# Embedding gathers, pairwise bilinear field interactions, then a three-layer MLP

A Trainium2 kernel in raw Bass, and a series of changes to it. Each change is traced through the code, then its result is given.

The batch is cut into six tiles of 128 to 512 rows, and TensorE, ScalarE and VectorE walk one shared list, `PLAN`, of couple copies, 124 interaction steps per tile, group sums and MLP stages. GpSimd gathers embedding rows into eight slots; TensorE transposes them and multiplies them by pair kernels into three rotating `y_banks`; ScalarE copies transposed couples into `xt`; VectorE multiplies each step's product by its partner fields into `prod`. TensorE then sums each group of `prod` into one of two accumulators, ScalarE copies each finished chunk of at most 32 steps into `h_in`, and `mlp1` to `mlp3` run on that tile while the next one, if any, is under way. A group's sum stands one group late in `PLAN`, so the last sum of a tile falls after the first group of the next tile; the final tile's last sum follows its own last step. Counting semaphores such as `y_full`, `y_read`, `summed` and `acc_read` order every hand-over.

## The inputs

The reference program's inputs, by name, type and shape:

~~~text
dense_ctx: float32 [2048, 16]
ids: int32 [2048, 32]
tbl_0: float32 [1000, 64]
tbl_1: float32 [125000, 64]
tbl_2: float32 [1250, 64]
tbl_3: float32 [12500, 64]
tbl_4: float32 [12500, 64]
tbl_5: float32 [1250, 64]
tbl_6: float32 [1000, 64]
tbl_7: float32 [1000, 64]
tbl_8: float32 [12500, 64]
tbl_9: float32 [12500, 64]
tbl_10: float32 [125000, 64]
tbl_11: float32 [12500, 64]
tbl_12: float32 [125000, 64]
tbl_13: float32 [12500, 64]
tbl_14: float32 [1250, 64]
tbl_15: float32 [1000, 64]
tbl_16: float32 [1250, 64]
tbl_17: float32 [1250, 64]
tbl_18: float32 [12500, 64]
tbl_19: float32 [1000, 64]
tbl_20: float32 [12500, 64]
tbl_21: float32 [1000, 64]
tbl_22: float32 [1000, 64]
tbl_23: float32 [1000, 64]
tbl_24: float32 [1000, 64]
tbl_25: float32 [1000, 64]
tbl_26: float32 [1250, 64]
tbl_27: float32 [1250, 64]
tbl_28: float32 [1000, 64]
tbl_29: float32 [1000, 64]
tbl_30: float32 [1000, 64]
tbl_31: float32 [1000, 64]
W_top1: float32 [544, 512]
b_top1: float32 [512]
W_top2: float32 [512, 256]
b_top2: float32 [256]
W_top3: float32 [256, 1]
L0_rec_kernels: float32 [496, 64, 64]
~~~

## The kernel

This version passes the check below.

~~~python
import concourse.bass as bass
from concourse import mybir
from contextlib import ExitStack
P = 128
BATCH, FIELDS, DIM = 2048, 32, 64
DENSE = 16
N1, N2 = 512, 256
COUPLES = FIELDS // 2
TILE = 512
WIDTHS = [128, 128, 256, 512, 512, 512]
TILES = len(WIDTHS)
GATHER_SLOTS = 8
XT_SLOTS = 20
FIRST_EXTRA = XT_SLOTS
EXTRAS = 4
Y_SLOTS = 3
GROUP_SLOTS = [4] * TILES
PROD_SLOTS = 8
SETS = COUPLES // 4
QUADRANTS = 4
STRIPS = 16
J1, J2 = N1 // P, N2 // P
K_CHUNKS = [2, 4, 8, 8, 8, 8, 8, 8, 8, 8, 8, 8, 8, 8, 8, 8, 6]
def steps_of_tile():
    steps = []
    for k in range(COUPLES):
        if k == COUPLES - 1:
            steps += [("inner", SETS - 1, n) for n in range(3)]
        steps += [("pair", k, m) for m in range(k - k % 2)]
        if k % 4 == 0 and k:
            steps += [("inner", k // 4 - 1, n) for n in range(3)]
    return steps
def inner_units(s, n):
    a, b, c, d, e, f, g, h = range(8 * s, 8 * s + 8)
    return [((a, (c, d)), (h, (e, f))),
            ((c, (b, d)), (f, (e, g))),
            ((g, (e, h)), (b, (a, d)))][n]
def units_of(step):
    kind, k, m = step
    if kind == "pair":
        return (2 * k, (2 * m, 2 * m + 1)), (2 * k + 1, (2 * m, 2 * m + 1))
    return inner_units(k, m)
STEPS = steps_of_tile()
N_STEPS = len(STEPS)
UNITS = 2 * N_STEPS
CHUNKS = -(-N_STEPS // (2 * STRIPS))
CHUNK_STEPS = 2 * STRIPS
PAIRS = FIELDS * (FIELDS - 1) // 2
assert sum(WIDTHS) == BATCH and 4 * UNITS // 2 >= PAIRS and sum(K_CHUNKS) == N_STEPS
def step_at(*step):
    return STEPS.index(step)
def k_chunk(d):
    c = 0
    while d >= sum(K_CHUNKS[:c + 1]):
        c += 1
    return c
def pack(t):
    return TILE // WIDTHS[t]
def groups(t):
    size = GROUP_SLOTS[t] * pack(t)
    return list(range(0, N_STEPS, size)) + [N_STEPS]
def group_number(t, d):
    return sum(len(groups(before)) - 1 for before in range(t)) + d // (GROUP_SLOTS[t] * pack(t))
def ends_chunk(t, g):
    end = groups(t)[g + 1]
    return end == N_STEPS or end % CHUNK_STEPS == 0
assert all(P % pack(t) == 0 and N_STEPS % pack(t) == 0 and CHUNK_STEPS % (GROUP_SLOTS[t] * pack(t)) == 0
           for t in range(TILES))
def unit_place(u):
    r = u % (QUADRANTS * STRIPS)
    return r % QUADRANTS, r // QUADRANTS
def last_step_of_couple(k):
    out = 0
    for d, (kind, a, b) in enumerate(STEPS):
        if kind == "pair" and k in (a, b) or kind == "inner" and a == k // 4:
            out = d
    return out
def first_step_of_couple(k):
    return min(d for d, (kind, a, _) in enumerate(STEPS) if kind == "pair" and a >= k)
def rowsets(t):
    return WIDTHS[t] // P
def first_block(t):
    return sum(WIDTHS[:t]) // P
AHEAD = 6
PAIR_STEPS = [8, 20, 36, 56, 72, 84, 100, 116]
PAUSED_TILES = 1
MLP_STEPS = (0, 8, 16, 24)
def first_tile_work():
    work = {d: [] for d in range(N_STEPS)}
    p = pack(0)
    for k in range(COUPLES):
        d = first_step_of_couple(k)
        d = d if k <= 8 else d - 3 if k < COUPLES - 1 else step_at("inner", SETS - 1, 0) - 9
        work[d // p * p].append(("couple", 0, k))
    for s, d in enumerate((first_step_of_couple(4), step_at("inner", 1, 0) - 6, step_at("inner", 2, 0) - 8,
                           step_at("inner", SETS - 1, 0) - 7)):
        work[d // p * p].append(("extra", 0, s))
    for j in range(0, AHEAD, 2):
        work[N_STEPS - 2 * (AHEAD - j)].append(("couples", 1, j))
    work[N_STEPS - 2 * AHEAD - 4].append(("fields", 0, 0))
    return work
def later_tile_work(t):
    work = {d: [] for d in range(N_STEPS)}
    p = pack(t)
    for j, d in enumerate(PAIR_STEPS):
        n = COUPLES * t + AHEAD + 2 * j
        if n < COUPLES * TILES:
            work[d // p * p].append(("couples", *divmod(n, COUPLES)))
        if AHEAD + 2 * j == COUPLES - 2:
            work[d // p * p + 4].append(("fields", t, 0))
    for d, what in zip(MLP_STEPS, (("mlp1", t - 1, 0), ("mlp1", t - 1, 1), ("mlp2", t - 1, 0), ("mlp3", t - 1, 0))):
        work[groups(t)[1] + d].append(what)
    work[0].append(("extra", t, 0))
    for s in range(1, SETS):
        work[(step_at("inner", s - 1, 2) + 10) // p * p].append(("extra", t, s))
    return work
def plan(t):
    work = first_tile_work() if t == 0 else later_tile_work(t)
    order = []
    for d in range(N_STEPS):
        order += work[d]
        order.append(("step", t, d))
        if d + 1 in groups(t):
            g = groups(t).index(d + 1) - 1
            if g > 0:
                order.append(("sum", t, g - 1))
            elif t > 0:
                order.append(("sum", t - 1, len(groups(t - 1)) - 2))
    if t == TILES - 1:
        order.append(("sum", t, len(groups(t)) - 2))
        order += [("mlp1", t, 0), ("mlp1", t, 1), ("mlp2", t, 0), ("mlp3", t, 0)]
    return order
PLAN = [what for t in range(TILES) for what in plan(t)]
Y_ORDER = [what for what in PLAN if what[0] not in ("sum", "extra") and (what[0] != "step" or what[2] % pack(what[1]) == 0)]
Y_USES = {what: u for u, what in enumerate(Y_ORDER)}
def runs_of(t):
    runs, d = [], 0
    while d < N_STEPS:
        (kind, k, m), n = STEPS[d], 1
        if d % pack(t) < pack(t) - 1 and kind == "pair" and STEPS[d + 1] == ("pair", k, m + 1):
            n = 1 + (slot_of(t, m + 1) == slot_of(t, m) + 1)
        runs.append((d, n))
        d += n
    return runs
def y_use(kind, t, n):
    return Y_USES[(kind, t, n // pack(t) * pack(t) if kind == "step" else n)]
def copy_use(t, k):
    for what in (("couple", t, k), ("couples", t, k), ("couples", t, k - 1)):
        if what in Y_USES:
            return Y_USES[what]
def act_uses_through(u):
    return sum(what[0] != "step" for what in Y_ORDER[:u + 1])
def copied(t, k):
    return act_uses_through(copy_use(t, k))
GATHER_LEAD = 56
STEPS_BEFORE = {}
_steps = 0
for _what in PLAN:
    STEPS_BEFORE[_what] = _steps
    _steps += _what[0] == "step"
FULL_STEPS = [0]
for _t in range(TILES):
    for _d in range(N_STEPS):
        FULL_STEPS.append(FULL_STEPS[-1] + WIDTHS[_t] / TILE)
def steps_before_gather(t, k, i):
    what = Y_ORDER[copy_use(t, k)]
    goal = FULL_STEPS[STEPS_BEFORE[what]] - GATHER_LEAD + i + 2 * rowsets(t) * (k - what[2])
    return sum(done <= goal for done in FULL_STEPS) - 1 if goal > 0 else 0
def slot_of(t, k):
    return (COUPLES * t + k) % XT_SLOTS
def slots_of(t, step):
    kind, k, m = step
    if kind == "pair":
        return slot_of(t, m), slot_of(t, m)
    return [(slot_of(t, 4 * k + 1), slot_of(t, 4 * k + 2)),
            (FIRST_EXTRA, FIRST_EXTRA + 2), (FIRST_EXTRA + 1, FIRST_EXTRA + 3)][m]
def tower_program(nc, dense, ids, tables, pair_k, w1, w1z, b1, w2, b2, w3, out):
    f32, i32 = mybir.dt.float32, mybir.dt.int32
    ACT = mybir.ActivationFunctionType
    ALU = mybir.AluOpType
    with ExitStack() as ctx:
        def sb(name, shape, dt=f32):
            return ctx.enter_context(nc.sbuf_tensor(name, shape, dt))
        def bank(name, shape):
            return ctx.enter_context(nc.psum_tensor(name, shape, f32))
        def sem(name):
            return ctx.enter_context(nc.semaphore(name))
        kw = sb("kw", [P, N_STEPS, P])
        xt = sb("xt", [P, XT_SLOTS + EXTRAS, TILE])
        prod = sb("prod", [P, PROD_SLOTS, 2 * TILE])
        rows = sb("rows", [P, GATHER_SLOTS, TILE // P, 2, DIM])
        h_in = sb("h_in", [P, CHUNKS, TILE])
        z_rows = sb("z_rows", [P, TILE // P, 2, DIM])
        z_in = sb("z_in", [P, TILE])
        h1 = sb("h1", [P, J1, TILE])
        h2 = sb("h2", [P, J2, TILE])
        w1_sb = sb("w1_sb", [P, CHUNKS, N1])
        w1z_sb = sb("w1z_sb", [P, N1])
        w2_sb = sb("w2_sb", [P, J1, N2])
        w3_sb = sb("w3_sb", [P, J2])
        b1_sb = sb("b1_sb", [P, J1])
        b2_sb = sb("b2_sb", [P, J2])
        ids_sb = sb("ids_sb", [P, BATCH // P, FIELDS], i32)
        ident = sb("ident", [P, P])
        spare = sb("spare", [P, 2 * P])
        ones_strip = sb("ones_strip", [P, 62])
        y_banks = [bank(f"y{i}", [P, 2, TILE]) for i in range(Y_SLOTS)]
        accs = [bank(f"acc{i}", [P, TILE]) for i in range(2)]
        ids_loaded = sem("ids_loaded")
        ident_zeroed = sem("ident_zeroed")
        strip_zeroed = sem("strip_zeroed")
        consts_made = sem("consts_made")
        z_rows_zeroed = sem("z_rows_zeroed")
        k_loaded = [sem(f"k_loaded{c}") for c in range(len(K_CHUNKS))]
        gathered = [sem(f"gathered{s}") for s in range(GATHER_SLOTS)]
        extra_made = sem("extra_made")
        y_full = sem("y_full")
        y_read = sem("y_read")
        act_read = sem("act_read")
        summed = sem("summed")
        acc_read = sem("acc_read")
        paused = sem("paused")
        fields_summed = sem("fields_summed")
        fields_doubled = sem("fields_doubled")
        dense_loaded = sem("dense_loaded")
        small_loaded = sem("small_loaded")
        weights_loaded = sem("weights_loaded")
        out_stored = sem("out_stored")
        block = ctx.enter_context(nc.Block())
        def y_part(t, d, n=1):
            u, w, i = y_use("step", t, d), WIDTHS[t], d % pack(t)
            y = y_banks[u % Y_SLOTS][:, :, i * w:(i + n) * w]
            return y if n == 1 else y.rearrange("p h (s b) -> p s h b", s=n)
        def prod_part(t, d, n=1):
            w, i = WIDTHS[t], d % (GROUP_SLOTS[t] * pack(t))
            slot = PROD_SLOTS // 2 * (group_number(t, d) % 2) + i // pack(t)
            first = i % pack(t) * 2 * w
            part = prod[:, slot, first:first + 2 * n * w]
            return part.rearrange("p (h b) -> p h b", h=2) if n == 1 else part.rearrange("p (s h b) -> p s h b", s=n, h=2)
        def couple(t, k):
            return COUPLES * t + k
        def rows_in(n):
            return sum(16 * 2 * rowsets(m // COUPLES) for m in range(n % GATHER_SLOTS, n + 1, GATHER_SLOTS))
        @block.gpsimd
        def _(pool):
            pool.memset(ident[:], 0.0).then_inc(ident_zeroed, 1)
            pool.wait_ge(ident_zeroed, 1)
            pool.affine_select(out=ident[:], in_=ident[:], compare_op=ALU.not_equal, fill=1.0, base=0,
                               pattern=[[-1, P]], channel_multiplier=1).then_inc(consts_made, 1)
            pool.wait_ge(ids_loaded, 16)
            for t in range(TILES):
                for k in range(COUPLES):
                    n = couple(t, k)
                    s = n % GATHER_SLOTS
                    if n >= GATHER_SLOTS:
                        pool.wait_ge(y_full, copy_use(*divmod(n - GATHER_SLOTS, COUPLES)) + 1)
                        pool.wait_ge(fields_summed, n - GATHER_SLOTS + 1)
                    for h in range(2):
                        for c in range(rowsets(t)):
                            f = 2 * k + h
                            b = first_block(t) + c
                            steps = steps_before_gather(t, k, rowsets(t) * h + c) if t > 0 else 0
                            if steps > 0:
                                pool.wait_ge(y_read, steps)
                            elif t < PAUSED_TILES:
                                pauses = 2 * rowsets(t) * k + rowsets(t) * h + c
                                if pauses > 0:
                                    pool.wait_ge(paused, pauses)
                                pool.memset(spare[:], 0.0).then_inc(paused, 1)
                            pool.indirect_dma_start(
                                out=rows[:, s, c, h, :], out_offset=None, in_=tables[f],
                                in_offset=bass.IndirectOffsetOnAxis(ap=ids_sb[:, b, f:f + 1], axis=0)
                            ).then_inc(gathered[s], 16)
            for s in range(GATHER_SLOTS):
                pool.wait_ge(gathered[s], rows_in(COUPLES * TILES - GATHER_SLOTS + s))
        @block.sync
        def _(sp):
            sp.dma_start(ids_sb[:], ids).then_inc(ids_loaded, 16)
            first = 0
            for c, n in enumerate(K_CHUNKS):
                sp.dma_start(kw[:, first:first + n, :],
                             pair_k[:, first * P:(first + n) * P].rearrange("p (k e) -> p k e", e=P)
                             ).then_inc(k_loaded[c], 16)
                first += n
            sp.dma_start(b1_sb[:], b1).then_inc(small_loaded, 16)
            sp.dma_start(b2_sb[:], b2).then_inc(small_loaded, 16)
            sp.dma_start(w3_sb[:], w3).then_inc(small_loaded, 16)
            sp.dma_start(w1_sb[:], w1).then_inc(weights_loaded, 16)
            sp.dma_start(w1z_sb[:], w1z).then_inc(weights_loaded, 16)
            sp.dma_start(w2_sb[:], w2).then_inc(weights_loaded, 16)
            sp.wait_ge(z_rows_zeroed, 1)
            for t in range(TILES):
                if t > 0:
                    sp.wait_ge(y_full, y_use("fields", t - 1, 0) + 1)
                for half in range(2):
                    sp.dma_start(z_rows[:, 0:rowsets(t), half, FIELDS:FIELDS + DENSE],
                                 dense[:, first_block(t):first_block(t) + rowsets(t), :]).then_inc(dense_loaded, 16)
        @block.scalar
        def _(act):
            def copy_couples(t, k, count):
                u = copy_use(t, k)
                w = WIDTHS[t]
                act.wait_ge(y_full, u + 1)
                if couple(t, k) >= XT_SLOTS:
                    before, kb = divmod(couple(t, k) + count - 1 - XT_SLOTS, COUPLES)
                    act.wait_ge(y_read, N_STEPS * before + last_step_of_couple(kb) + 1)
                s = slot_of(t, k)
                nc.scalar.copy(xt[:, s:s + count, 0:w], y_banks[u % Y_SLOTS][:, 0:count, 0:w]).then_inc(act_read, 1)
            def make_extra(t, s):
                b, d, e = [slot_of(t, 4 * s + n) for n in range(3)]
                g = slot_of(t, 4 * s + 3)
                act.wait_ge(act_read, copied(t, 4 * s + 3))
                if s > 0:
                    act.wait_ge(y_read, N_STEPS * t + step_at("inner", s - 1, 2) + 1)
                elif t > 0:
                    act.wait_ge(y_read, N_STEPS * (t - 1) + step_at("inner", SETS - 1, 2) + 1)
                x0, x1, x2, x3 = range(FIRST_EXTRA, FIRST_EXTRA + EXTRAS)
                w = WIDTHS[t]
                nc.scalar.copy(xt[0:DIM, x0, 0:w], xt[DIM:P, b, 0:w]).then_inc(extra_made, 1)
                nc.scalar.copy(xt[0:DIM, x3, 0:w], xt[0:DIM, b, 0:w]).then_inc(extra_made, 1)
                nc.scalar.copy(xt[DIM:P, x0:x3 + 1:3, 0:w], xt[DIM:P, d:d + 1, 0:w].to_broadcast([DIM, 2, w])
                               ).then_inc(extra_made, 1)
                nc.scalar.copy(xt[0:DIM, x1:x2 + 1, 0:w], xt[0:DIM, e:e + 1, 0:w].to_broadcast([DIM, 2, w])
                               ).then_inc(extra_made, 1)
                nc.scalar.copy(xt[DIM:P, x2, 0:w], xt[0:DIM, g, 0:w]).then_inc(extra_made, 1)
                nc.scalar.copy(xt[DIM:P, x1, 0:w], xt[DIM:P, g, 0:w]).then_inc(extra_made, 1)
            def read_acc(t, c):
                act.wait_ge(summed, group_number(t, min(CHUNK_STEPS * (c + 1), N_STEPS) - 1) + 1)
                if t > 0:
                    act.wait_ge(y_full, y_use("mlp1", t - 1, 1) + 1)
                w = WIDTHS[t]
                nc.scalar.copy(h_in[:, c, 0:w], accs[(CHUNKS * t + c) % 2][:, 0:w]).then_inc(acc_read, 1)
            def read_fields(t):
                u = y_use("fields", t, 0)
                w = WIDTHS[t]
                act.wait_ge(y_full, u + 1)
                nc.scalar.copy(z_in[:, 0:w], y_banks[u % Y_SLOTS][:, 0, 0:w]).then_inc(act_read, 1)
            def read_mlp1(t, pair):
                u = y_use("mlp1", t, pair)
                w = WIDTHS[t]
                if t == 0 and pair == 0:
                    act.wait_ge(small_loaded, 48)
                elif pair == 0:
                    act.wait_ge(y_full, y_use("mlp2", t - 1, 0) + 1)
                    act.wait_ge(out_stored, 16 * t)
                act.wait_ge(y_full, u + 1)
                for h in range(2):
                    j = 2 * pair + h
                    last = nc.scalar.activation(h1[:, j, 0:w], y_banks[u % Y_SLOTS][:, h, 0:w], ACT.Relu,
                                                bias=b1_sb[:, j:j + 1])
                last.then_inc(act_read, 1)
            def read_mlp2(t):
                u = y_use("mlp2", t, 0)
                w = WIDTHS[t]
                if t > 0:
                    act.wait_ge(y_full, y_use("mlp3", t - 1, 0) + 1)
                act.wait_ge(y_full, u + 1)
                for j in range(J2):
                    last = nc.scalar.activation(h2[:, j, 0:w], y_banks[u % Y_SLOTS][:, j, 0:w], ACT.Relu,
                                                bias=b2_sb[:, j:j + 1])
                last.then_inc(act_read, 1)
            def read_mlp3(t):
                u = y_use("mlp3", t, 0)
                w = WIDTHS[t]
                act.wait_ge(y_full, u + 1)
                nc.scalar.copy(h1[0:1, 0, 0:w], y_banks[u % Y_SLOTS][0:1, 0, 0:w]).then_inc(act_read, 1)
                act.wait_ge(act_read, act_uses_through(u))
                act.dma_start(out[0:1, P * first_block(t):P * first_block(t) + w], h1[0:1, 0, 0:w]
                              ).then_inc(out_stored, 16)
            for what, t, n in PLAN:
                if what == "couple":
                    copy_couples(t, n, 1)
                elif what == "couples":
                    copy_couples(t, n, 2)
                elif what == "extra":
                    make_extra(t, n)
                elif what == "sum" and ends_chunk(t, n):
                    read_acc(t, groups(t)[n] // CHUNK_STEPS)
                elif what == "fields":
                    read_fields(t)
                elif what == "mlp1":
                    read_mlp1(t, n)
                elif what == "mlp2":
                    read_mlp2(t)
                elif what == "mlp3":
                    read_mlp3(t)
            act.wait_ge(out_stored, 16 * TILES)
        @block.vector
        def _(dve):
            dve.memset(ones_strip[:], 0.0).then_inc(strip_zeroed, 1)
            dve.memset(z_rows[:], 0.0).then_inc(z_rows_zeroed, 1)
            dve.wait_ge(strip_zeroed, 1)
            dve.memset(ones_strip[0:DIM, 30:31], 1.0).then_inc(consts_made, 1)
            dve.memset(ones_strip[DIM:P, 31:32], 1.0).then_inc(consts_made, 1)
            dve.wait_ge(z_rows_zeroed, 1)
            def field_sums(t, k):
                n = couple(t, k)
                dve.wait_ge(gathered[n % GATHER_SLOTS], rows_in(n))
                if k == 0 and t > 0:
                    dve.wait_ge(y_full, y_use("fields", t - 1, 0) + 1)
                nc.vector.reduce_sum(z_rows[:, 0:rowsets(t), 0, 2 * k:2 * k + 2],
                                     rows[:, n % GATHER_SLOTS, 0:rowsets(t), :, :], axis=mybir.AxisListType.X
                                     ).then_inc(fields_summed, 1)
                if k == COUPLES - 1:
                    dve.wait_ge(fields_summed, n + 1)
                    nc.vector.tensor_copy(z_rows[:, 0:rowsets(t), 1, 0:FIELDS], z_rows[:, 0:rowsets(t), 0, 0:FIELDS]
                                          ).then_inc(fields_doubled, 1)
            def multiply(t, d, n):
                g = group_number(t, d)
                w = WIDTHS[t]
                if d % pack(t) == 0:
                    dve.wait_ge(y_full, y_use("step", t, d) + 1)
                if g >= 2 and d in groups(t):
                    dve.wait_ge(summed, g - 1)
                if STEPS[d][0] == "inner" and STEPS[d][2] > 0:
                    dve.wait_ge(extra_made, 6 * (SETS * t + STEPS[d][1] + 1))
                m0, m1 = slots_of(t, STEPS[d])
                if n == 2:
                    x = xt[:, m0:m0 + 2, 0:w].rearrange("p s (h b) -> p s h b", h=1).to_broadcast([P, 2, 2, w])
                elif m0 == m1:
                    x = xt[:, m0:m0 + 1, 0:w].to_broadcast([P, 2, w])
                elif m0 < m1:
                    x = xt[:, m0:m1 + 1:m1 - m0, 0:w]
                nc.vector.tensor_tensor(prod_part(t, d, n), y_part(t, d, n), x, ALU.mult).then_inc(y_read, n)
            runs = [dict(runs_of(t)) for t in range(TILES)]
            for what, t, n in PLAN:
                if what == "couple":
                    field_sums(t, n)
                elif what == "couples":
                    field_sums(t, n)
                    field_sums(t, n + 1)
                elif what == "step" and n in runs[t]:
                    multiply(t, n, runs[t][n])
        @block.tensor
        def _(pe):
            def take_y(u):
                if u >= Y_SLOTS:
                    kind, t, d = Y_ORDER[u - Y_SLOTS]
                    if kind == "step":
                        pe.wait_ge(y_read, N_STEPS * t + d + pack(t))
                    else:
                        pe.wait_ge(act_read, act_uses_through(u - Y_SLOTS))
                return y_banks[u % Y_SLOTS]
            def transpose_couples(t, k, count):
                y = None
                for h in range(count):
                    n = couple(t, k + h)
                    s = n % GATHER_SLOTS
                    pe.wait_ge(gathered[s], rows_in(n))
                    if h == 0:
                        y = take_y(copy_use(t, k))
                    for c in range(rowsets(t)):
                        last = nc.tensor.transpose(y[:, h, P * c:P * c + P],
                                                   rows[:, s, c, :, :].rearrange("p h d -> p (h d)"), ident[:])
                last.then_inc(y_full, 1)
            def do_step(t, d):
                units = units_of(STEPS[d])
                pe.wait_ge(act_read, copied(t, max(units[0][0], units[1][0]) // 2))
                if t == 0 and (d == 0 or k_chunk(d) != k_chunk(d - 1)):
                    pe.wait_ge(k_loaded[k_chunk(d)], 16)
                if d % pack(t) == 0:
                    take_y(y_use("step", t, d))
                y = y_part(t, d)
                w = WIDTHS[t]
                for h in range(2):
                    part = slice(DIM * h, DIM * h + DIM)
                    last = nc.tensor.matmul(y[:, h, :], kw[part, d, :], xt[part, slot_of(t, units[h][0] // 2), 0:w],
                                            start=True, stop=True)
                if d % pack(t) == pack(t) - 1:
                    last.then_inc(y_full, 1)
            def sum_group(t, g):
                first, end = groups(t)[g:g + 2]
                c = CHUNKS * t + first // CHUNK_STEPS
                acc = accs[c % 2]
                w = WIDTHS[t]
                if first % CHUNK_STEPS == 0 and c >= 2:
                    pe.wait_ge(acc_read, c - 1)
                pe.wait_ge(y_read, N_STEPS * t + end)
                for u in range(2 * first, 2 * end):
                    q, s = unit_place(u)
                    last = nc.tensor.matmul(acc[32 * q:32 * q + 32, 0:w], ones_strip[:, 30 - 2 * s:62 - 2 * s],
                                            prod_part(t, u // 2)[:, u % 2, :],
                                            start=s == 0, stop=ends_chunk(t, g) and u >= 2 * end - QUADRANTS)
                last.then_inc(summed, 1)
            def transpose_fields(t):
                pe.wait_ge(fields_doubled, t + 1)
                pe.wait_ge(dense_loaded, 32 * (t + 1))
                y = take_y(y_use("fields", t, 0))
                for c in range(rowsets(t)):
                    last = nc.tensor.transpose(y[:, 0, P * c:P * c + P],
                                               z_rows[:, c, :, :].rearrange("p h d -> p (h d)"), ident[:])
                last.then_inc(y_full, 1)
            def mlp1(t, pair):
                if pair == 0:
                    if t == 0:
                        pe.wait_ge(weights_loaded, 48)
                    pe.wait_ge(acc_read, CHUNKS * (t + 1))
                    pe.wait_ge(act_read, act_uses_through(y_use("fields", t, 0)))
                w = WIDTHS[t]
                y = take_y(y_use("mlp1", t, pair))
                for h in range(2):
                    j = 2 * pair + h
                    for c in range(CHUNKS):
                        nc.tensor.matmul(y[:, h, 0:w], w1_sb[:, c, j * P:(j + 1) * P], h_in[:, c, 0:w],
                                         start=c == 0, stop=False)
                for h in range(2):
                    part = slice(DIM * h, DIM * h + DIM)
                    j = 2 * pair + h
                    last = nc.tensor.matmul(y[:, h, 0:w], w1z_sb[part, j * P:(j + 1) * P], z_in[part, 0:w],
                                            start=False, stop=True)
                last.then_inc(y_full, 1)
            def mlp2(t):
                pe.wait_ge(act_read, act_uses_through(y_use("mlp1", t, 1)))
                y = take_y(y_use("mlp2", t, 0))
                w = WIDTHS[t]
                for j in range(J2):
                    for c in range(J1):
                        last = nc.tensor.matmul(y[:, j, 0:w], w2_sb[:, c, j * P:(j + 1) * P], h1[:, c, 0:w],
                                                start=c == 0, stop=c == J1 - 1)
                last.then_inc(y_full, 1)
            def mlp3(t):
                pe.wait_ge(act_read, act_uses_through(y_use("mlp2", t, 0)))
                y = take_y(y_use("mlp3", t, 0))
                w = WIDTHS[t]
                for c in range(J2):
                    last = nc.tensor.matmul(y[0:1, 0, 0:w], w3_sb[:, c:c + 1], h2[:, c, 0:w],
                                            start=c == 0, stop=c == J2 - 1)
                last.then_inc(y_full, 1)
            pe.wait_ge(consts_made, 3)
            for what, t, n in PLAN:
                if what == "couple":
                    transpose_couples(t, n, 1)
                elif what == "couples":
                    transpose_couples(t, n, 2)
                elif what == "step":
                    do_step(t, n)
                elif what == "sum":
                    sum_group(t, n)
                elif what == "fields":
                    transpose_fields(t)
                elif what == "mlp1":
                    mlp1(t, n)
                elif what == "mlp2":
                    mlp2(t)
                elif what == "mlp3":
                    mlp3(t)
def kernel(**inputs):
    import numpy as np
    import concourse.bacc as bacc
    from concourse.bass_utils import run_bass_kernel_spmd
    f32 = mybir.dt.float32
    nc = bacc.Bacc("TRN2", target_bir_lowering=False, num_devices=1)
    arrays = {}
    def dram_in(name, a):
        a = np.ascontiguousarray(a)
        arrays[name] = a
        return nc.dram_tensor(name, a.shape, mybir.dt.from_np(a.dtype), kind="ExternalInput").ap()
    ids = np.asarray(inputs["ids"]).reshape(BATCH // P, P, FIELDS).transpose(1, 0, 2)
    dense = np.asarray(inputs["dense_ctx"]).reshape(BATCH // P, P, DENSE).transpose(1, 0, 2)
    index = {}
    for i in range(FIELDS):
        for j in range(i + 1, FIELDS):
            index[(i, j)] = len(index)
    pair_k = np.asarray(inputs["L0_rec_kernels"])
    w_top1 = np.asarray(inputs["W_top1"])
    k = np.zeros((P, N_STEPS, P), pair_k.dtype)
    w1 = np.zeros((CHUNKS, P, N1), w_top1.dtype)
    for d, step in enumerate(STEPS):
        for h, (i, targets) in enumerate(units_of(step)):
            u = 2 * d + h
            q, s = unit_place(u)
            for n, f in enumerate(targets):
                pair = index[(min(i, f), max(i, f))]
                k[DIM * h:DIM * h + DIM, d, DIM * n:DIM * n + DIM] = pair_k[pair] if i < f else pair_k[pair].T
                w1[u // (QUADRANTS * STRIPS), 32 * q + 2 * s + n] = w_top1[FIELDS + pair]
    w1z = np.zeros((P, N1), w_top1.dtype)
    for half in (0, DIM):
        w1z[half:half + FIELDS] = w_top1[:FIELDS]
        w1z[half + FIELDS:half + FIELDS + DENSE] = w_top1[FIELDS + PAIRS:]
    args = [
        dram_in("dense", dense),
        dram_in("ids", ids),
        [dram_in(f"tbl_{f}", np.asarray(inputs[f"tbl_{f}"])) for f in range(FIELDS)],
        dram_in("pair_k", k.reshape(P, N_STEPS * P)),
        dram_in("w1", w1.transpose(1, 0, 2)),
        dram_in("w1z", w1z),
        dram_in("b1", np.asarray(inputs["b_top1"]).reshape(J1, P).T),
        dram_in("w2", np.asarray(inputs["W_top2"]).reshape(J1, P, N2).transpose(1, 0, 2)),
        dram_in("b2", np.asarray(inputs["b_top2"]).reshape(J2, P).T),
        dram_in("w3", np.asarray(inputs["W_top3"]).reshape(J2, P).T),
        nc.dram_tensor("out", (1, BATCH), f32, kind="ExternalOutput").ap(),
    ]
    tower_program(nc, *args)
    r = run_bass_kernel_spmd(nc, [arrays], core_ids=[0])
    return r.results[0]["out"].reshape(BATCH, 1)
~~~

## The check

Each version is built for the chip and then run in the instruction-level simulator with its race detector on. The run must end, and the outputs must be finite and agree with the reference within bounds. A version can fail by a data race (a PSUM bank conflict among them), a semaphore race, a deadlock, NaN or inf, wrong values, a read of memory that it has not written, or a refusal by the build. The simulator fills memory that was never written with NaN and refuses most reads of bytes that still belong to an earlier tile.

## Change 1, to the kernel above

~~~diff
--- before.py
+++ after.py
@@ -7,15 +7,15 @@
 N1, N2 = 512, 256
 COUPLES = FIELDS // 2
 TILE = 512
-WIDTHS = [128, 128, 256, 512, 512, 512]
+WIDTHS = [128, 256, 512, 512, 512, 128]
 TILES = len(WIDTHS)
 GATHER_SLOTS = 8
 XT_SLOTS = 20
 FIRST_EXTRA = XT_SLOTS
 EXTRAS = 4
 Y_SLOTS = 3
-GROUP_SLOTS = [4] * TILES
-PROD_SLOTS = 8
+GROUP_SLOTS = 4
+PROD_SLOTS = 2 * GROUP_SLOTS
 SETS = COUPLES // 4
 QUADRANTS = 4
 STRIPS = 16
@@ -57,14 +57,14 @@
 def pack(t):
     return TILE // WIDTHS[t]
 def groups(t):
-    size = GROUP_SLOTS[t] * pack(t)
+    size = GROUP_SLOTS * pack(t)
     return list(range(0, N_STEPS, size)) + [N_STEPS]
 def group_number(t, d):
-    return sum(len(groups(before)) - 1 for before in range(t)) + d // (GROUP_SLOTS[t] * pack(t))
+    return sum(len(groups(before)) - 1 for before in range(t)) + d // (GROUP_SLOTS * pack(t))
 def ends_chunk(t, g):
     end = groups(t)[g + 1]
     return end == N_STEPS or end % CHUNK_STEPS == 0
-assert all(P % pack(t) == 0 and N_STEPS % pack(t) == 0 and CHUNK_STEPS % (GROUP_SLOTS[t] * pack(t)) == 0
+assert all(P % pack(t) == 0 and N_STEPS % pack(t) == 0 and CHUNK_STEPS % (GROUP_SLOTS * pack(t)) == 0
            for t in range(TILES))
 def unit_place(u):
     r = u % (QUADRANTS * STRIPS)
@@ -227,16 +227,14 @@
         weights_loaded = sem("weights_loaded")
         out_stored = sem("out_stored")
         block = ctx.enter_context(nc.Block())
-        def y_part(t, d, n=1):
+        def y_part(t, d):
             u, w, i = y_use("step", t, d), WIDTHS[t], d % pack(t)
-            y = y_banks[u % Y_SLOTS][:, :, i * w:(i + n) * w]
-            return y if n == 1 else y.rearrange("p h (s b) -> p s h b", s=n)
-        def prod_part(t, d, n=1):
-            w, i = WIDTHS[t], d % (GROUP_SLOTS[t] * pack(t))
-            slot = PROD_SLOTS // 2 * (group_number(t, d) % 2) + i // pack(t)
+            return y_banks[u % Y_SLOTS][:, :, i * w:i * w + w]
+        def prod_part(t, d):
+            w, i = WIDTHS[t], d % (GROUP_SLOTS * pack(t))
+            slot = GROUP_SLOTS * (group_number(t, d) % 2) + i // pack(t)
             first = i % pack(t) * 2 * w
-            part = prod[:, slot, first:first + 2 * n * w]
-            return part.rearrange("p (h b) -> p h b", h=2) if n == 1 else part.rearrange("p (s h b) -> p s h b", s=n, h=2)
+            return prod[:, slot, first:first + 2 * w].rearrange("p (h b) -> p h b", h=2)
         def couple(t, k):
             return COUPLES * t + k
         def rows_in(n):
@@ -405,7 +403,7 @@
                     dve.wait_ge(fields_summed, n + 1)
                     nc.vector.tensor_copy(z_rows[:, 0:rowsets(t), 1, 0:FIELDS], z_rows[:, 0:rowsets(t), 0, 0:FIELDS]
                                           ).then_inc(fields_doubled, 1)
-            def multiply(t, d, n):
+            def multiply(t, d):
                 g = group_number(t, d)
                 w = WIDTHS[t]
                 if d % pack(t) == 0:
@@ -415,22 +413,19 @@
                 if STEPS[d][0] == "inner" and STEPS[d][2] > 0:
                     dve.wait_ge(extra_made, 6 * (SETS * t + STEPS[d][1] + 1))
                 m0, m1 = slots_of(t, STEPS[d])
-                if n == 2:
-                    x = xt[:, m0:m0 + 2, 0:w].rearrange("p s (h b) -> p s h b", h=1).to_broadcast([P, 2, 2, w])
-                elif m0 == m1:
+                if m0 == m1:
                     x = xt[:, m0:m0 + 1, 0:w].to_broadcast([P, 2, w])
                 elif m0 < m1:
                     x = xt[:, m0:m1 + 1:m1 - m0, 0:w]
-                nc.vector.tensor_tensor(prod_part(t, d, n), y_part(t, d, n), x, ALU.mult).then_inc(y_read, n)
-            runs = [dict(runs_of(t)) for t in range(TILES)]
+                nc.vector.tensor_tensor(prod_part(t, d), y_part(t, d), x, ALU.mult).then_inc(y_read, 1)
             for what, t, n in PLAN:
                 if what == "couple":
                     field_sums(t, n)
                 elif what == "couples":
                     field_sums(t, n)
                     field_sums(t, n + 1)
-                elif what == "step" and n in runs[t]:
-                    multiply(t, n, runs[t][n])
+                elif what == "step":
+                    multiply(t, n)
         @block.tensor
         def _(pe):
             def take_y(u):
~~~

The change reorders `WIDTHS` so that the last tile is 128 wide, makes `GROUP_SLOTS` a scalar, and issues one multiply per step instead of merging adjacent pair steps. Two things are to be checked: whether `y_read` still reaches each count that `take_y` and `sum_group` wait for, and whether a packed last tile keeps `mlp1` of the tile before it ahead of the `read_acc` that rewrites `h_in`.

`steps_of_tile` yields 124 steps, and the vector loop now calls `multiply(t, n)` for each, with `.then_inc(y_read, 1)`; six tiles give 744 increments. `take_y` waits for `N_STEPS * t + d + pack(t)`, the count after the last product of the pack that begins at `d`, three uses back. `sum_group` waits for `N_STEPS * t + end`, and `PLAN` places that sum after the group's last step. Both targets count only multiplies that stand earlier in `PLAN`, and the Vector queue is strict FIFO, so each count is reached.

The last tile has pack 4, so its first groups start at 0, 16, 32, 48. `plan` appends the sum of group 30 of the tile before after step 15, and ScalarE's `read_acc` there makes `acc_read` 20, the count `mlp1` needs. The two `mlp1` stages precede steps 16 and 24. The new tile's chunk 0 is summed after step 47, and its `read_acc` first waits for `y_use("mlp1", t - 1, 1) + 1`. The Trainium skill's TensorE page has matmuls complete in program order, so every `h_in` read is over.

Verdict: it passes the check.

Result: the version passed the check.

## Change 2, on top of change 1

~~~diff
--- before.py
+++ after.py
@@ -84,7 +84,7 @@
 AHEAD = 6
 PAIR_STEPS = [8, 20, 36, 56, 72, 84, 100, 116]
 PAUSED_TILES = 1
-MLP_STEPS = (0, 8, 16, 24)
+MLP_STEPS = (4, 12, 20, 28)
 def first_tile_work():
     work = {d: [] for d in range(N_STEPS)}
     p = pack(0)
@@ -109,7 +109,7 @@
         if AHEAD + 2 * j == COUPLES - 2:
             work[d // p * p + 4].append(("fields", t, 0))
     for d, what in zip(MLP_STEPS, (("mlp1", t - 1, 0), ("mlp1", t - 1, 1), ("mlp2", t - 1, 0), ("mlp3", t - 1, 0))):
-        work[groups(t)[1] + d].append(what)
+        work[d].append(what)
     work[0].append(("extra", t, 0))
     for s in range(1, SETS):
         work[(step_at("inner", s - 1, 2) + 10) // p * p].append(("extra", t, s))
@@ -133,15 +133,6 @@
 PLAN = [what for t in range(TILES) for what in plan(t)]
 Y_ORDER = [what for what in PLAN if what[0] not in ("sum", "extra") and (what[0] != "step" or what[2] % pack(what[1]) == 0)]
 Y_USES = {what: u for u, what in enumerate(Y_ORDER)}
-def runs_of(t):
-    runs, d = [], 0
-    while d < N_STEPS:
-        (kind, k, m), n = STEPS[d], 1
-        if d % pack(t) < pack(t) - 1 and kind == "pair" and STEPS[d + 1] == ("pair", k, m + 1):
-            n = 1 + (slot_of(t, m + 1) == slot_of(t, m) + 1)
-        runs.append((d, n))
-        d += n
-    return runs
 def y_use(kind, t, n):
     return Y_USES[(kind, t, n // pack(t) * pack(t) if kind == "step" else n)]
 def copy_use(t, k):
@@ -152,7 +143,7 @@
     return sum(what[0] != "step" for what in Y_ORDER[:u + 1])
 def copied(t, k):
     return act_uses_through(copy_use(t, k))
-GATHER_LEAD = 56
+GATHER_LEAD = 48
 STEPS_BEFORE = {}
 _steps = 0
 for _what in PLAN:
~~~

The change counts `MLP_STEPS`, now 4, 12, 20 and 28, from each tile's start rather than its first group's end, lowers `GATHER_LEAD` to 48 and deletes `runs_of`. Two things are to be checked: whether `mlp1` follows the previous tile's last `sum_group` in `PLAN` for every `pack(t)`, and whether each gather's `y_read` wait names only steps that can finish without that gather.

`plan` appends the previous tile's last sum once the first group ends: after step 3 for pack 1, step 7 for pack 2, step 15 for pack 4. `work[d].append(what)` puts the first `mlp1` stage before step 4 for every pack. That order is right for pack 1 and wrong for the 256-wide second tile and the 128-wide last one; the second tile comes first.

There TensorE meets `pe.wait_ge(acc_read, CHUNKS * (t + 1))` for tile 0, asking 4. Tile 0's chunks end with groups 1, 3, 5 and 7; only the first three of those sums stand earlier, so `acc_read` is 3. The fourth needs `sum_group` of group 7, which TensorE issues only after `mlp1` and steps 4 to 7. ScalarE's fourth `read_acc` also stands behind `read_mlp1`, which waits for the `y_full` increment of that same `mlp1`. TensorE waits for ScalarE and ScalarE for TensorE.

For the gathers, `goal` is at least 33 full steps below the couple's own place, since the added terms reach 15 against 48. They name only earlier steps and add no circle.

Verdict: it deadlocks.

Result: the version deadlocked.

~~~text
DeadlockException: Deadlock detected!
simulate(): machine quiescent with 14 timeline(s) still parked — deadlock:
  Core 0: PE waits for ACT, ACT waits for PE.
  Core 0: PE is stuck at I-5214 (EventSemaphore, just before kernel.py:490): acc_read (Sem135) is 3 and must be >= 4. ACT I-2418 (TensorCopy, kernel.py:321) would add 1, but comes 2 instructions after I-2415, where ACT is stuck; 20 more instructions would add to it.
  Core 0: ACT is stuck at I-2415 (Activation, kernel.py:338): y_full (Sem131) is 53 and must be >= 54. PE I-5224 (Matmult, kernel.py:495) would 
~~~

## Change 3, on top of change 1

~~~diff
--- before.py
+++ after.py
@@ -84,7 +84,7 @@
 AHEAD = 6
 PAIR_STEPS = [8, 20, 36, 56, 72, 84, 100, 116]
 PAUSED_TILES = 1
-MLP_STEPS = (0, 8, 16, 24)
+MLP_STEPS = (4, 12, 20, 28)
 def first_tile_work():
     work = {d: [] for d in range(N_STEPS)}
     p = pack(0)
@@ -133,15 +133,6 @@
 PLAN = [what for t in range(TILES) for what in plan(t)]
 Y_ORDER = [what for what in PLAN if what[0] not in ("sum", "extra") and (what[0] != "step" or what[2] % pack(what[1]) == 0)]
 Y_USES = {what: u for u, what in enumerate(Y_ORDER)}
-def runs_of(t):
-    runs, d = [], 0
-    while d < N_STEPS:
-        (kind, k, m), n = STEPS[d], 1
-        if d % pack(t) < pack(t) - 1 and kind == "pair" and STEPS[d + 1] == ("pair", k, m + 1):
-            n = 1 + (slot_of(t, m + 1) == slot_of(t, m) + 1)
-        runs.append((d, n))
-        d += n
-    return runs
 def y_use(kind, t, n):
     return Y_USES[(kind, t, n // pack(t) * pack(t) if kind == "step" else n)]
 def copy_use(t, k):
@@ -152,7 +143,7 @@
     return sum(what[0] != "step" for what in Y_ORDER[:u + 1])
 def copied(t, k):
     return act_uses_through(copy_use(t, k))
-GATHER_LEAD = 56
+GATHER_LEAD = 48
 STEPS_BEFORE = {}
 _steps = 0
 for _what in PLAN:
~~~

The change moves the four MLP stages four steps later after each tile's first group, lowers `GATHER_LEAD` to 48 and deletes `runs_of`. Two things are to be checked: whether `mlp1` of the previous tile has read `h_in` before `read_acc` stores the new tile's first chunk, and whether every MLP stage falls on a multiple of `pack(t)`, so that `y_full` rises in `Y_ORDER`.

`groups(t)[1]` is 16, 8 or 4 for pack 4, 2 or 1, and the previous tile's last sum is appended just before that step. The two `mlp1` stages now stand before steps 20 and 28, 12 and 20, or 8 and 16. ScalarE's `read_acc` of the fourth chunk therefore precedes `read_mlp1`, and `acc_read` reaches `CHUNKS * (t + 1)`. The new tile's first chunk ends at step 32 and is summed one group later, after step 47, 39 or 35. Its `read_acc` also waits for `y_use("mlp1", t - 1, 1) + 1`, whose increment sits on the last `mlp1` matmul, so `h_in` has been read.

`Y_ORDER` numbers a pack at its first step, while `do_step` raises `y_full` only when `d % pack(t) == pack(t) - 1`. Every stage lies at `4 * pack(t)` plus 4, 12, 20 or 28, a multiple of 4 and so of each pack. No stage splits a pack, and `y_full` rises in `Y_ORDER`.

A lead of 48 exceeds the 15 that `goal` can gain, so gathers wait only for earlier steps. `runs_of` has no caller.

Verdict: it passes the check.

Result: the version passed the check.

## Change 4, on top of change 3

~~~diff
--- before.py
+++ after.py
@@ -84,7 +84,7 @@
 AHEAD = 6
 PAIR_STEPS = [8, 20, 36, 56, 72, 84, 100, 116]
 PAUSED_TILES = 1
-MLP_STEPS = (4, 12, 20, 28)
+MLP_STEPS = (0, 8, 16, 24)
 def first_tile_work():
     work = {d: [] for d in range(N_STEPS)}
     p = pack(0)
@@ -109,7 +109,7 @@
         if AHEAD + 2 * j == COUPLES - 2:
             work[d // p * p + 4].append(("fields", t, 0))
     for d, what in zip(MLP_STEPS, (("mlp1", t - 1, 0), ("mlp1", t - 1, 1), ("mlp2", t - 1, 0), ("mlp3", t - 1, 0))):
-        work[groups(t)[1] + d].append(what)
+        work[d].append(what)
     work[0].append(("extra", t, 0))
     for s in range(1, SETS):
         work[(step_at("inner", s - 1, 2) + 10) // p * p].append(("extra", t, s))
~~~

The change places the previous tile's MLP stages at steps 0, 8, 16 and 24 counted from the tile's start instead of from its first group's end. Two things are to be checked: whether the `sum_group` and `read_acc` that bring `acc_read` to `mlp1`'s count precede `mlp1` in `PLAN`, and whether each stage falls between packed steps, so that `y_full` counts follow `Y_ORDER`.

`plan` emits `work[d]` before step `d`, and appends the previous tile's last sum only after step `groups(t)[1] - 1`. With `work[d].append(what)`, the first `mlp1` stage stands before step 0. In the 256-wide second tile the sum of tile 0's group 7 comes after step 7. Tile 0's chunks end with groups 1, 3, 5 and 7, and three of those sums are already in place, so ScalarE can bring `acc_read` to 3.

TensorE then stops at `pe.wait_ge(acc_read, CHUNKS * (t + 1))`, which asks 4. The fourth `read_acc` needs `summed` from a `sum_group` that TensorE issues only after this `mlp1` and eight steps. On ScalarE it also stands behind `read_mlp1`. Tile 0 and its look-ahead hold 51 entries of `Y_ORDER`, so `read_mlp1` waits for `y_full` 52, which only the blocked `mlp1` raises. Each engine waits for the other. Every later tile has the same misplacement, but the second tile meets it first.

Steps 0, 8, 16 and 24 are multiples of 4, so no stage splits a pack and the `y_full` numbering is intact; the circle alone stops the program.

Verdict: it deadlocks.

Result: the version deadlocked.

~~~text
DeadlockException: Deadlock detected!
simulate(): machine quiescent with 7 timeline(s) still parked — deadlock:
  Core 0: PE waits for ACT, ACT waits for PE.
  Core 0: PE is stuck at I-5200 (EventSemaphore, just before kernel.py:490): acc_read (Sem135) is 3 and must be >= 4. ACT I-2418 (TensorCopy, kernel.py:321) would add 1, but comes 9 instructions after I-2407, where ACT is stuck; 20 more instructions would add to it.
  Core 0: ACT is stuck at I-2407 (Activation, kernel.py:338): y_full (Sem131) is 51 and must be >= 52. PE I-5210 (Matmult, kernel.py:495) would add 1, but comes 10 instructions after I-5200, where PE is stuck; 530 more instructions would add to it.
[cut]
~~~
